# A change to a kernel

A Trainium2 kernel in raw Bass. Each change is traced through the code before it is run; then its result is given, and at the end why.

## The inputs

From the reference program:

~~~python
kernel_name = 'mk_decoder_preln_d1_seqx_r8_c416c8'
~~~

The reference program's inputs, by name, type and shape:

~~~text
x: float32 [64, 64, 128]
ctx_1024: float32 [64, 64, 128]
mask_BxSxS2_if1: int32 [64, 64, 64]
L0_attn_wq: float32 [128, 128]
L0_attn_bq: float32 [128]
L0_attn_wk: float32 [128, 128]
L0_attn_bk: float32 [128]
L0_attn_wv: float32 [128, 128]
L0_attn_bv: float32 [128]
L0_attn_wo: float32 [128, 128]
L0_attn_bo: float32 [128]
L0_xattn_qw: float32 [128, 128]
L0_xattn_qb: float32 [128]
L0_xattn_kw: float32 [128, 128]
L0_xattn_kb: float32 [128]
L0_xattn_vw: float32 [128, 128]
L0_xattn_vb: float32 [128]
L0_xattn_ow: float32 [128, 128]
L0_xattn_ob: float32 [128]
L0_ffn_centroids: float32 [8, 128]
L0_ffn_ln_g: float32 [8, 128]
L0_ffn_ln_b: float32 [8, 128]
L0_ffn_w1: float32 [8, 512, 128]
L0_ffn_b1: float32 [8, 512]
L0_ffn_w2: float32 [8, 128, 512]
L0_ffn_b2: float32 [8, 128]
~~~

## The kernel

This version passes the check below. Parts that the changes do not touch are left out, as marked.

~~~python
import concourse.bass as bass
from concourse import mybir
from contextlib import ExitStack
B, S, D, H = 64, 64, 128, 16
HD = D // H
E, F = 8, 512
P = 128
T = B * S
NT = T // P
CHUNK = 512
UNITS = CHUNK // P
SEQS = CHUNK // S
NCH = T // CHUNK
GROUPS = 4
GH = H // GROUPS
PAIRS = H // 2
STK = 96
FC = F // P
FT = 40
EPS = 1e-5
MASKED = -2.0 ** 40
SCALE = HD ** -0.5
WCOLS = F + F + FC + D
PH = 4
ITERS = NCH // 2
C_ID, C_TRI, C_COS, C_SIN = 0, 128, 256, 320
C_MASK = 384
C_RANK = 388
C_SEG = 396
C_IOTA = C_SEG + E * NT
C_END = C_IOTA + FT
(WQ, WQR, WK, WKR, WV, WO, XQ, XK, XV, XO) = range(10)
def decoder_layer(nc, x, ctx_in, mask_q, mask_k, wts, bias_cols, bv_cols, bo_rows, consts, centro, ln_g, ln_b,
                  w1t, w2t, b1c, b2, out):
    f32, f16, bf16, i32 = mybir.dt.float32, mybir.dt.float16, mybir.dt.bfloat16, mybir.dt.int32
    ALU, ACT, AX = mybir.AluOpType, mybir.ActivationFunctionType, mybir.AxisListType
    es = ExitStack()
    with es:
        def sb(name, shape, dt=f32):
            return es.enter_context(nc.sbuf_tensor(name, shape, dt))
        def sem(name):
            return es.enter_context(nc.semaphore(name))
        xs_dram = nc.dram_tensor("sorted_in", (FT * P, D), f32, kind="Internal").ap()
        ys_dram = nc.dram_tensor("sorted_out", (FT * P, D), f32, kind="Internal").ap()
        cst = sb("cst", [P, C_END])
# ... lines 46 to 73 left out
        kbd = [m[0:STK, :].rearrange("p (g b s t) -> p g b s t", g=GROUPS, b=SEQS, s=GH) for m in kbd_mem]
# ... lines 75 to 96 left out
        def late_sb(i, *dims):
            size = 1
            for d in dims:
                size *= d
            got, late[i] = late[i][:, 0:size], late[i][:, size:]
            return got if len(dims) == 1 else got.rearrange("p (a b) -> p a b", a=dims[0])
# ... lines 103 to 135 left out
        bank = [es.enter_context(nc.psum_tensor(f"bank{i}", [P, 512], f32)) for i in range(8)]
# ... lines 137 to 146 left out
        p_mm, p_read = sem("p_mm"), [sem("p_read0"), sem("p_read1")]
        rope_ok, hi_ok, lo_ok = sem("rope_ok"), sem("hi_ok"), sem("lo_ok")
        kbd_ok = sem("kbd_ok")
        a_mm, mx_ok, b_mm, exp_ok, pv_mm = sem("a_mm"), sem("mx_ok"), sem("b_mm"), sem("exp_ok"), sem("pv_mm")
# ... lines 151 to 167 left out
        FU = 8
        wflat = wpack[:, :, :].rearrange("p e c -> p (e c)")
        START = 1
        EXP0, PV0 = 2, 4
        XT0, RELU0, Y0 = 2, 2, 4
        STEPS_SELF = [[[], []], [["T"], ["K", "Kr"]], [["Q", "Qr"], ["L", "SK0", "SK1", "SK2", "SK3"]],
                      [["A", "SQ0", "SQ1", "SQ2", "SQ3"], ["V0", "V1"]]]
        STEPS_CROSS = [[[], []], [["T", "C"], ["K"]], [["Q"], ["SK0", "SK1", "SK2", "SK3"]],
                       [["SQ0", "SQ1", "SQ2", "SQ3"], ["V0", "V1"]]]
        SELF_ITEMS = [n for step in STEPS_SELF for part in step for n in part]
        CROSS_ITEMS = [n for step in STEPS_CROSS for part in step for n in part]
        def items(k):
            return SELF_ITEMS if k % PH < 2 else CROSS_ITEMS
        def step_items(k, u, after):
            return (STEPS_SELF if k % PH < 2 else STEPS_CROSS)[u][after]
        BODY_USES = 2 * len(SELF_ITEMS) + 2 * len(CROSS_ITEMS)
        def finish_place(it, k, name):
            if isinstance(it, int) and it == ITERS - 1:
                return PH, {"L": "T", "A": "K"}[name] if k < PH else {"L": "Kr", "A": "Q"}[name]
            return k + 1, name
        def finished(it, k):
            return it * 2 + (k - 2)
        def place(k, item):
            return sum(len(items(j)) for j in range(k)) + items(k).index(item)
        def pbank(k, item):
            return place(k, item) % 2
        def written(it, k, item):
            return it * BODY_USES + (place(k, item) + 1)
        def earlier_read(it, k, item):
            return it * (BODY_USES // 2) + place(k, item) // 2
        def read_out(it, k, item):
            return it * (BODY_USES // 2) + (place(k, item) // 2 + 1)
        block = es.enter_context(nc.Block())
        @block.sync
        def _(sp):
            def load_x(row, k):
                sp.dma_start(xin[k % 2][:, :, :],
                             x[bass.ds(row, CHUNK), :].rearrange("(u p) d -> p u d", p=P)).then_inc(x_in[k % 2], 16)
            def load_ctx(row, k):
                sp.dma_start(cin[k % 2][:, :, :],
                             ctx_in[bass.ds(row, CHUNK), :].rearrange("(u p) d -> p u d", p=P)).then_inc(c_in[k % 2], 16)
            def load_masks(row, k):
                for side, m in enumerate((mask_q, mask_k)):
                    sp.dma_start(mraw[k % 2][:, side, :, :],
                                 m[bass.ds(row, CHUNK), :].rearrange("(u p) s -> p u s", p=P)).then_inc(m_in[k % 2], 16)
            sp.dma_start(cst[:, :], consts).then_inc(w_in, 16)
            load_x(0 * CHUNK, 0)
            sp.dma_start(w[:, :, :], wts.rearrange("n i o -> i n o")).then_inc(w_in, 16)
# ... lines 216 to 246 left out
            def load_tile(tile, r):
                row = sp.snap(tile * P)
                expert = sp.value_load(et[0:1, bass.ds(tile, 1)], min_val=0, max_val=E - 1)
                col = sp.snap(expert * WCOLS)
                sp.dma_start(xt[r][:, :], xs_dram[bass.ds(row, P), :]).then_inc(xt_in[r], 16)
                sp.dma_start(wb[r][:, :], wflat[:, bass.ds(col, WCOLS)]).then_inc(wb_in[r], 16)
            def store_and_load(i, last):
                for j in range(FU):
                    sp.wait_ge(y_ok, i * FU + (j + 1 + Y0))
                    sp.dma_start(ys_dram[bass.ts(i * FU + j, P), :], yt[j % 4][:, :]).then_inc(yt_out[j % 4], 16)
                    if not (last and j + 4 >= FU):
                        load_tile(i * FU + (j + 4), j % 4)
# ... lines 259 to 269 left out
        def _(pe):
            def item(it, k, name):
                if name in "LA":
                    if k > PH - 1:
                        (transpose_rows if name == "L" else affinity)(it, k - 1)
                    else:
                        pe.wait_ge(p_read[pbank(k, name)], earlier_read(it, k, name))
                        pe.sem_inc(p_read[pbank(k, name)], 1)
                        pe.wait_ge(p_mm, written(it, k, name) - 1)
# ... lines 279 to 281 left out
                if place(k, name) > 1 or k > 0:
                    pe.wait_ge(p_read[pbank(k, name)], earlier_read(it, k, name))
                self_attn = k % PH < 2
                src = xnT if self_attn else cxT
# ... lines 286 to 293 left out
                elif name[0] == "S":
# ... lines 295 to 298 left out
                    for hl, halves in enumerate((phi[part], plo[part])):
                        last = nc.tensor.matmul(bk[0:STK, :], sel16[:, part, hl, g, :], halves[:, :], start=hl == 0, stop=hl == 1)
                elif name in ("V0", "V1"):
                    for j in range(4):
                        seq = 4 * int(name[1]) + j
                        last = nc.tensor.matmul(bk[:, j * D:(j + 1) * D], src[:, seq, :, :].rearrange("p a s -> p (a s)"),
                                                w[:, WV if self_attn else XV, :], start=True, stop=True)
                else:
                    if name == "K":
                        for n in ("T",) if self_attn else ("T", "C"):
                            pe.wait_ge(p_read[pbank(k, n)], read_out(it, k, n))
                    wi = {"Q": WQ, "Qr": WQR, "K": WK, "Kr": WKR}[name] if self_attn else {"Q": XQ, "K": XK}[name]
                    last = nc.tensor.matmul(bk[:, :].rearrange("p (b s) -> p b s", b=SEQS), w[:, wi, :], (xnT if name[0] == "Q" else src)[:, :, 0, :], start=True, stop=True)
                last.then_inc(p_mm, 1)
            UB = PH * UNITS
            def bank_for(it, k, name):
                kk, nm = finish_place(it, k, name)
                pe.wait_ge(p_read[pbank(kk, nm)], earlier_read(it, kk, nm))
                return bankP[pbank(kk, nm)]
            def transpose_rows(it, k):
                bk = bank_for(it, k, "L")
                pe.wait_ge(xl_ok, finished(it, k))
                for u in range(UNITS):
                    last = nc.tensor.transpose(bk[:, u * P:(u + 1) * P], xl[:, u, :], ident)
                last.then_inc(p_mm, 1)
            def affinity(it, k):
                bk = bank_for(it, k, "A")
                kl, nl = finish_place(it, k, "L")
                pe.wait_ge(p_read[pbank(kl, nl)], read_out(it, kl, nl))
                for u in range(UNITS):
                    last = nc.tensor.matmul(bk[:, u * E:(u + 1) * E], xlT[:, u, :], cT[:, :], start=True, stop=True)
                last.then_inc(p_mm, 1)
            def scores(it, k, u):
                par = k % 2
                if u == 0 and k % PH > 1:
                    pe.wait_ge(madd_ok, it * 2 + (k - 1))
                if u == 0:
                    pe.wait_ge(kbd_ok, it * (PH * GH) + (k + 1) * GH)
                    for name in ("SQ2", "SQ3"):
                        pe.wait_ge(p_read[pbank(k, name)], read_out(it, k, name))
                for h in range(2):
                    if k > 0 or u > 0:
                        pe.wait_ge(mx_ok, it * 2 * UB + (2 * (k * UNITS + u) - 1 + h))
                    cross = k % PH > 1
                    if cross:
                        nc.tensor.matmul(bankA[h][:, :], idb[:, :], madd[par][:, 0, u, :].unsqueeze(1).broadcast_to([P, 8, S]),
                                         start=True, stop=False, skip_group_check=True)
                    for gl in range(2):
                        g = 2 * h + gl
                        for b in range(2):
                            tok = slice(u * P + b * S, u * P + (b + 1) * S)
                            last = nc.tensor.matmul(
                                bankA[h][b * S:(b + 1) * S, gl * 256:(gl + 1) * 256], qs[par][:, g, tok],
                                kbd[par][:, g, 2 * u + b, :, :].rearrange("p s t -> p (s t)"), start=not cross, stop=True, skip_group_check=cross)
                    last.then_inc(a_mm, 1)
            def scores_t(it, k, u, b):
                par = k % 2
                if b == 0:
                    pe.wait_ge(mx_ok, it * 2 * UB + 2 * (k * UNITS + u + 1))
                pe.wait_ge(exp_ok, it * 2 * UB + (2 * (k * UNITS + u) + b - 1 + EXP0))
                tok = slice(u * P + b * S, u * P + (b + 1) * S)
                for pr in range(PAIRS):
                    for t in range(2):
                        nc.tensor.matmul(bankB[b][t * S:(t + 1) * S, pr * S:(pr + 1) * S],
                                         mx[u % 2][:, 2 * pr + t:2 * pr + t + 1].broadcast_to([P, S]),
                                         negid[:, b * S:(b + 1) * S], start=(pr == 0), stop=False, skip_group_check=True)
                for pr in range(PAIRS):
                    g, s0 = pr // 2, 2 * (pr % 2)
                    last = nc.tensor.matmul(bankB[b][:, pr * S:(pr + 1) * S], kbd[par][:, g, 2 * u + b, s0:s0 + 2, :].rearrange("p s t -> p (s t)"),
                                            qs[par][:, g, tok], start=False, stop=(pr == PAIRS - 1), skip_group_check=True)
                if k % PH > 1:
                    last = nc.tensor.matmul(bankB[b][:, :], dupid[b][:, :, :].rearrange("p a s -> p (a s)"),
                                            madd[par][:, 1, u, :].unsqueeze(1).broadcast_to([P, PAIRS, S]),
                                            start=False, stop=True, skip_group_check=True)
                last.then_inc(b_mm, 1)
            def attend(it, k, u):
                par = k % 2
                if u == 0:
                    for name in ("V0", "V1"):
                        pe.wait_ge(p_read[pbank(k, name)], read_out(it, k, name))
                pe.wait_ge(on_ok, it * UB + (k * UNITS + u + START))
                for b in range(2):
                    pe.wait_ge(exp_ok, it * 2 * UB + (2 * (k * UNITS + u) + b + 1 + EXP0))
                    for pr in range(PAIRS):
                        last = nc.tensor.matmul(bankO[b * S:(b + 1) * S, pr * 18:(pr + 1) * 18],
# ... lines 384 to 386 left out
            def out_transpose(it, k, u):
                pe.wait_ge(on_ok, it * UB + (k * UNITS + u + 1 + START))
                pe.wait_ge(res_ok, it * UB + (k * UNITS + u + START))
                nc.tensor.transpose(bankY[:, 0:P], on[:, :, :].rearrange("p h d -> p (h d)"), ident).then_inc(ot_mm, 1)
            def out_project(it, k, u):
                pe.wait_ge(ot_ok, it * UB + (k * UNITS + u + 1))
                nc.tensor.matmul(bankY[:, P:2 * P], onT[:, :], w[:, WO if k % PH < 2 else XO, :],
                                 start=True, stop=True).then_inc(wo_mm, 1)
            pe.sem_inc(pv_mm, PV0)
            for s in (ot_mm, b_mm, h_mm):
# ... lines 397 to 414 left out
            last.then_inc(b1_mm, 1)
            def phase(it, k, last=False):
                for u in range(UNITS):
                    ahead = not last
                    scores_t(it, k, u, 0)
                    if k or u:
                        out_transpose(it, *((k, u - 1) if u else (k - 1, UNITS - 1)))
                    scores_t(it, k, u, 1)
                    if k or u:
                        out_project(it, *((k, u - 1) if u else (k - 1, UNITS - 1)))
                    if last and u == 3:
                        affinity(it, k)
                    for name in step_items(k + 1, u, 0) if ahead else ():
                        item(it, k + 1, name)
                    if ahead or u < UNITS - 1:
                        scores(it, k + (u + 1) // UNITS, (u + 1) % UNITS)
                    attend(it, k, u)
                    if last and u == 2:
                        transpose_rows(it, k)
                    for name in step_items(k + 1, u, 1) if ahead else ():
                        item(it, k + 1, name)
# ... lines 436 to 447 left out
            nc.tensor.matmul(bankP[1][:, 0:E * NT], ones[:, :], oh[:, :, :].rearrange("p e t -> p (e t)"),
                             start=True, stop=True).then_inc(rank_mm, 1)
            pe.wait_ge(rank_ok, 1)
            def up_t(i, j):
                pe.wait_ge(xt_in[j % 4], i * (FU // 4 * 16) + (j // 4 + 1) * 16)
                pe.wait_ge(xtT_ok, i * FU + (j - 1 + XT0))
                nc.tensor.transpose(bankA[j % 2][:, 0:P], xt[j % 4][:, :], ident).then_inc(xtT_mm, 1)
            def up(i, j):
                pe.wait_ge(xtT_ok, i * FU + (j + 1 + XT0))
                pe.wait_ge(wb_in[j % 4], i * (FU // 4 * 16) + (j // 4 + 1) * 16)
                pe.wait_ge(relu_act, i * FU + (j - 1 + RELU0))
                pe.wait_ge(relu_dve, i * FU + (j - 1 + Y0))
                for c in range(FC):
                    dst = (bankB, bankP)[c // 2][j % 2]
                    last = nc.tensor.matmul(dst[:, (c % 2) * P:(c % 2 + 1) * P], wb[j % 4][:, c * P:(c + 1) * P], xtT[j % 2][:, :],
                                            start=True, stop=True)
                last.then_inc(h_mm, 1)
            def down(i, j):
                pe.wait_ge(relu_act, i * FU + (j + 1 + RELU0))
                pe.wait_ge(relu_dve, i * FU + (j + 1 + Y0))
                pe.wait_ge(y_ok, i * FU + (j - 1 + Y0))
                dst = (bankO, bankY)[j % 2]
                for c in range(FC):
                    last = nc.tensor.matmul(dst[:, 0:D], hT[j % 2][:, c, :], wb[j % 4][:, F + c * P:F + (c + 1) * P],
                                            start=(c == 0), stop=(c == FC - 1))
                last.then_inc(y_mm, 1)
# ... lines 474 to 483 left out
        def _(act):
            UB = PH * UNITS
# ... lines 486 to 490 left out
            def copy_rows(it, k, name, dst):
                act.wait_ge(p_mm, written(it, k, name))
                nc.scalar.activation(dst[:, :, :, :], bankP[pbank(k, name)][:, :].rearrange("p (b s) -> p b s", b=SEQS)
                                     .unsqueeze(2).broadcast_to([P, SEQS, 2, S]), ACT.Copy).then_inc(p_read[pbank(k, name)], 1)
            def high(it, k, part):
                name = "KQ"[part]
                if k % PH < 2:
                    act.wait_ge(rope_ok, it * 4 + (2 * (k if k < 2 else k - 2) + part + 1))
                    nc.scalar.activation(phi[part][:, :], p32[part][:, :], ACT.Copy).then_inc(hi_ok, 1)
                else:
                    bk = bankP[pbank(k, name)]
                    bias = bcol[:, 5 - part:6 - part]
                    act.wait_ge(p_mm, written(it, k, name))
                    nc.scalar.activation(phi[part][:, :], bk[:, :], ACT.Identity, bias=bias).then_inc(hi_ok, 1)
                    act.wait_ge(lo_ok, it * (PH * 2) + (k * 2 - 1 + part))
                    nc.scalar.activation(p32[part][:, :], bk[:, :], ACT.Identity, bias=bias).then_inc(p_read[pbank(k, name)], 1)
            def values(it, k, name):
                bk, j = bankP[pbank(k, name)], int(name[1])
                if k > 0:
                    act.wait_ge(pv_mm, it * 2 * UB + ((k - 1) * 2 * UNITS + PV0))
                act.wait_ge(p_mm, written(it, k, name))
                src = bk[:, :].rearrange("p (b r t d) -> p b r t d", b=4, r=PAIRS, t=2)
                for t in range(2):
                    half = slice(t * S, (t + 1) * S)
                    ins = nc.scalar.activation(v9[k % 2][half, 4 * j:4 * j + 4, :, t, 0:HD], src[half, :, :, t, :], ACT.Copy)
                ins.then_inc(p_read[pbank(k, name)], 1)
            def stack(it, k, name):
                bk, g = bankP[pbank(k, name)], int(name[2])
                act.wait_ge(p_mm, written(it, k, name))
                nc.scalar.activation((ks if name[1] == "K" else qs[k % 2])[:, g, :], bk[0:STK, :], ACT.Copy)\
                    .then_inc(p_read[pbank(k, name)], 1)
            def copy_rows_t(it, k):
                kk, nm = finish_place(it, k, "L")
                act.wait_ge(p_mm, written(it, kk, nm))
                nc.scalar.activation(xlT[:, :, :].rearrange("p a d -> p (a d)"), bankP[pbank(kk, nm)][:, :], ACT.Copy)\
                    .then_inc(p_read[pbank(kk, nm)], 1)
            def exps(it, k, u, b):
                act.wait_ge(b_mm, it * 2 * UB + (2 * (k * UNITS + u) + b + 1 + START))
                act.wait_ge(pv_mm, it * 2 * UB + (2 * (k * UNITS + u) + b - 3 + PV0))
                nc.scalar.activation(prob[(2 * u + b) % 4][:, :], bankB[b][:, :], ACT.Exp, scale=SCALE).then_inc(exp_ok, 1)
            def copy_out_t(it, k, u):
                act.wait_ge(ot_mm, it * UB + (k * UNITS + u + 1 + START))
                nc.scalar.activation(onT[:, :], bankY[:, 0:P], ACT.Copy).then_inc(ot_ok, 1)
            def prepare(it, k, names):
                for name in names:
                    if name == "T":
                        copy_rows(it, k, name, xnT)
                    elif name == "C":
                        copy_rows(it, k, name, cxT)
                    elif name in ("K", "Q"):
                        high(it, k, 0 if name == "K" else 1)
                    elif name[0] == "S":
                        stack(it, k, name)
                    elif name == "L" and k > PH - 1:
                        copy_rows_t(it, k - 1)
                    elif name in ("V0", "V1"):
                        values(it, k, name)
            act.wait_ge(bo_mm, 1)
            nc.scalar.activation(bo_eff[:, :, :].rearrange("p a d -> p (a d)"), bankY[:, 0:2 * P], ACT.Copy).then_inc(bo_done, 1)
            act.wait_ge(v9_ok, 1)
            prepare(0, 0, items(0))
            def expert_rows(it, k):
                for u in range(UNITS):
                    ins = nc.scalar.activation(
                        xhat[:, bass.ds(it * (2 * UNITS) + ((k - 3) * UNITS + u), 1), :].rearrange("p a d -> p (a d)"),
                        xl[:, u, :], ACT.Copy, scale=r2[:, u:u + 1])
                ins.then_inc(xhat_ok, 1)
            def phase(it, k, last=False):
                for u in range(UNITS):
                    ahead = not last
                    exps(it, k, u, 0)
                    if ahead and u == 2:
                        prepare(it, k + 1, ["K"])
                    if k or u:
                        copy_out_t(it, *((k, u - 1) if u else (k - 1, UNITS - 1)))
                    exps(it, k, u, 1)
                    if last and u == 2:
                        copy_rows_t(it, k)
                    if ahead:
                        prepare(it, k + 1, [n for after in range(2) for n in step_items(k + 1, u, after) if n != "K"])
                    if k > 2 and u == 3:
                        expert_rows(it, k)
            phase(0, 0)
            with act.Fori(0, ITERS - 1) as it:
                for k in range(1, PH + 1):
                    phase(it, k)
            for k in range(1, PH):
                phase(ITERS - 1, k, k == PH - 1)
            copy_out_t(ITERS - 1, PH - 1, UNITS - 1)
            copy_rows_t(ITERS - 1, PH)
            expert_rows(ITERS - 1, PH)
            act.wait_ge(amax_ok, 1)
            nc.scalar.activation(alpha[:, :], amax[:, :], ACT.Exp, scale=-1.0).then_inc(sig_ok, 1)
            with act.Fori(0, FT // FU) as i:
                for j in range(FU):
                    act.wait_ge(xtT_mm, i * FU + (j + 1))
                    act.wait_ge(h_mm, i * FU + (max(j - 1, 0) + START))
                    nc.scalar.activation(xtT[j % 2][:, :], bankA[j % 2][:, 0:P], ACT.Copy).then_inc(xtT_ok, 1)
                    act.wait_ge(h_mm, i * FU + (j + 1 + START))
                    act.wait_ge(y_mm, i * FU + (j - 1 + Y0))
                    for c in range(2):
                        ins = nc.scalar.activation(hT[j % 2][:, c, :], bankB[j % 2][:, c * P:(c + 1) * P], ACT.Relu,
                                                   bias=wb[j % 4][:, 2 * F + c:2 * F + c + 1])
                    ins.then_inc(relu_act, 1)
        @block.vector
        def _(dve):
            UB = PH * UNITS
            for s in [on_ok, res_ok] + yt_out:
                dve.sem_inc(s, START)
            for i in range(2):
                nc.vector.memset(v9[i][:, :, :, :, :], 0.0).then_inc(v9_zero, 1)
            dve.wait_ge(v9_zero, 2)
            for i in range(2):
                for t in range(2):
                    ins = nc.vector.memset(v9[i][t * S:(t + 1) * S, :, :, t, HD], 1.0)
            ins.then_inc(v9_ok, 1)
            nc.vector.memset(sel16[:, :, :, :, :], 0.0).then_inc(sel_zero, 1)
            nc.vector.memset(ones[:, :], 1.0).then_inc(setup_dve, 1)
            dve.wait_ge(w_in, 80)
            nc.vector.tensor_scalar(negid[:, :], ident, -1.0, None, ALU.mult).then_inc(setup_dve, 1)
            nc.vector.tensor_copy(idb[:, :], ident).then_inc(setup_dve, 1)
            for b in range(2):
                for t in range(2):
                    nc.vector.tensor_copy(dupid[b][:, t, :], cst[:, C_ID + b * S:C_ID + (b + 1) * S]).then_inc(setup_dve, 1)
            dve.wait_ge(sel_zero, 1)
            for part, blocks in enumerate((((0, 2), (1,)), ((0, 1), (2,)))):
                for hl in range(2):
                    for blk in blocks[hl]:
                        ins = nc.vector.tensor_copy(sel16[:, part, hl, :, 32 * blk:32 * blk + 32],
                                                    ident.rearrange("p (g r) -> p g r", g=GROUPS))
            ins.then_inc(setup_dve, 1)
            def rows(k, u):
                return (xin if k % PH < 2 else x1)[k % 2][:, u, :]
            def row_stats(it, k, u):
                if k % PH < 2:
                    if u == 0:
                        dve.wait_ge(x_in[k % 2], it * 16 + (k // PH + 1) * 16)
                else:
                    dve.wait_ge(res_ok, it * UB + ((k - 2) * UNITS + u + 1 + START))
                ins = nc.vector.bn_stats(stats[:, u, :], rows(k, u))
                if u == UNITS - 1:
                    ins.then_inc(ln_own, 1)
            def moments(it, k):
                dve.wait_ge(ln_own, it * PH + (k + 1))
                nc.vector.memset(scratch[:, 0:1], 0.0).then_inc(spare, 1)
                for u in range(UNITS):
                    ins = nc.vector.bn_aggr(mv[:, u, :], stats[:, u, :])
                ins.then_inc(ln_stats, 1)
            def norm(it, k):
                if k > 0:
                    dve.wait_ge(p_mm, written(it, k - 1, "T"))
                dve.wait_ge(rstd_ok, it * PH + (k + 1))
                for u in range(UNITS):
                    ins = nc.vector.tensor_scalar(xn[:, u, :], rows(k, u), mv[:, u, 0:1], rstd[:, u:u + 1], ALU.subtract, ALU.mult)
                ins.then_inc(xn_ok, 1)
            def rotate(it, k, name):
                part = 0 if name[0] == "K" else 1
                if name in ("K", "Q") and k > 0:
                    dve.wait_ge(lo_ok, it * (PH * 2) + (2 * k - 1 + part))
                dve.wait_ge(p_mm, written(it, k, name))
                rot = len(name) > 1
                bi = {"Q": 0, "Qr": 1, "K": 2, "Kr": 3}[name]
                col = C_SIN if rot else C_COS
                nc.vector.scalar_tensor_tensor(
                    (t_sin if rot else p32)[part][:, :].rearrange("p (b s) -> p b s", b=SEQS),
                    bankP[pbank(k, name)][:, :].rearrange("p (b s) -> p b s", b=SEQS), bcol[:, bi:bi + 1],
                    cst[:, col:col + S].unsqueeze(1).broadcast_to([P, SEQS, S]), ALU.add, ALU.mult).then_inc(p_read[pbank(k, name)], 1)
            def mask_terms(it, k):
                dve.wait_ge(m_in[k % 2], it * 32 + 32)
                dve.wait_ge(b_mm, it * 2 * UB + ((k - 1) * 2 * UNITS + START))
                nc.vector.tensor_scalar(madd[k % 2][:, :, :, :], mraw[k % 2][:, :, :, :], 0.0, MASKED, ALU.is_equal, ALU.mult)\
                    .then_inc(madd_ok, 1)
            def mask_keys(it, k):
                for name in ("SK2", "SK3"):
                    dve.wait_ge(p_read[pbank(k, name)], read_out(it, k, name))
                if k > 0:
                    dve.wait_ge(b_mm, it * 2 * UB + ((k - 1) * 2 * UNITS + START))
                for s in range(GH):
                    nc.vector.tensor_scalar(kbd[k % 2][:, :, :, s, :], ks[:, :, :].rearrange("p g (b t) -> p g b t", b=SEQS), cst[0:STK, C_MASK + s:C_MASK + s + 1],
                                            None, ALU.mult).then_inc(kbd_ok, 1)
            def maxima(it, k, u):
                if k > 0 or u > 0:
                    dve.wait_ge(b_mm, it * 2 * UB + (2 * (k * UNITS + u) - 2 + START))
                for h in range(2):
                    dve.wait_ge(a_mm, it * 2 * UB + (2 * (k * UNITS + u) + h + 1))
                    nc.vector.tensor_reduce(mx[u % 2][:, 8 * h:8 * h + 8], bankA[h][:, :].rearrange("p (h t) -> p h t", t=S),
                                            AX.X, ALU.max).then_inc(mx_ok, 1)
            def normalise(it, k, u):
                dve.wait_ge(pv_mm, it * 2 * UB + (2 * (k * UNITS + u) + 2 + PV0))
                o9 = bankO[:, 0:H * 9].rearrange("p (h d) -> p h d", h=H)
                nc.vector.reciprocal(rden[:, :], o9[:, :, HD]).then_inc(rden_ok, 1)
                dve.wait_ge(rden_ok, it * UB + (k * UNITS + u + 1))
                dve.wait_ge(ot_mm, it * UB + (k * UNITS + u + START))
                nc.vector.tensor_tensor(on[:, :, :], o9[:, :, 0:HD], rden[:, :].unsqueeze(2).broadcast_to([P, H, HD]),
                                        ALU.mult).then_inc(on_ok, 1)
            def residual(it, k, u):
                dve.wait_ge(wo_mm, it * UB + (k * UNITS + u + 1))
                if u == 0:
                    dve.wait_ge(xb_ok, it * PH + (k + 1))
                if k % PH < 2:
                    dst = x1[k % 2][:, u, :]
                else:
                    dst = x2[:, bass.ds(it * (2 * UNITS) + ((k % 2) * UNITS + u), 1), :].rearrange("p a d -> p (a d)")
                nc.vector.tensor_tensor(dst, bankY[:, P:2 * P], xb[k % 2][:, u, :], ALU.add).then_inc(res_ok, 1)
            for u in range(UNITS):
                row_stats(0, 0, u)
            moments(0, 0)
            norm(0, 0)
            for name in ("K", "Kr", "Q", "Qr"):
                rotate(0, 0, name)
            mask_keys(0, 0)
            maxima(0, 0, 0)
            def out_stats(it, k, u):
                dve.wait_ge(res_ok, it * UB + (k * UNITS + u + 1 + START))
                nc.vector.memset(scratch[:, 1:2], 0.0).then_inc(spare, 1)
                ins = nc.vector.bn_stats(stat3[:, u, :], x2[:, bass.ds(it * (2 * UNITS) + ((k % 2) * UNITS + u), 1), :]
                                         .rearrange("p a d -> p (a d)"))
                if u == UNITS - 1:
                    ins.then_inc(mv3_own, 1)
            def out_moments(it, k):
                dve.wait_ge(mv3_own, finished(it, k))
                nc.vector.memset(scratch[:, 2:3], 0.0).then_inc(spare, 1)
                for u in range(UNITS):
                    ins = nc.vector.bn_aggr(mv3[:, u, :], stat3[:, u, :])
                ins.then_inc(mv3_ok, 1)
            def third_norm(it, k):
                dve.wait_ge(b1_mm, 1)
                dve.wait_ge(scaled, 1)
                dve.wait_ge(xhat_ok, finished(it, k) - 1 + START)
                dve.wait_ge(base_ok, finished(it, k) - 1 + START)
                dve.wait_ge(r_ok, finished(it, k))
                for u in range(UNITS):
                    ins = nc.vector.tensor_scalar(xl[:, u, :], x2[:, bass.ds(it * (2 * UNITS) + ((k - 3) * UNITS + u), 1), :]
                                                  .rearrange("p a d -> p (a d)"), mv3[:, u, 0:1], r1[:, u:u + 1],
                                                  ALU.subtract, ALU.mult)
                ins.then_inc(xl_ok, 1)
            def copy_affinity(it, k):
                kk, nm = finish_place(it, k, "A")
                dve.wait_ge(p_mm, written(it, kk, nm))
                nc.vector.tensor_copy(aff[:, bass.ds(it * (2 * UNITS) + (k - 3) * UNITS, UNITS), :],
                                      bankP[pbank(kk, nm)][:, 0:UNITS * E].rearrange("p (u e) -> p u e", e=E))\
                    .then_inc(p_read[pbank(kk, nm)], 1)
            def finish_unit(it, pk, pu):
                residual(it, pk, pu)
                if pk % PH < 2:
                    row_stats(it, pk + 2, pu)
                else:
                    out_stats(it, pk, pu)
            def phase(it, k, last=False):
                for u in range(UNITS):
                    ahead = not last
                    if k or u:
                        finish_unit(it, *((k, u - 1) if u else (k - 1, UNITS - 1)))
                    if k > 2 and u == 3:
                        copy_affinity(it, k)
                    if ahead:
                        if u == 0:
                            if (k + 1) % PH < 2:
                                for v in range(UNITS):
                                    row_stats(it, k + 1, v)
                            moments(it, k + 1)
                        if u == 1 and (k + 1) % PH > 1:
                            mask_terms(it, k + 1)
                        if u == 2 and (k + 1) % PH < 2:
                            rotate(it, k + 1, "Q")
                            rotate(it, k + 1, "Qr")
                        if u == UNITS - 1:
                            mask_keys(it, k + 1)
                    if k > 2 and u == 0:
                        out_moments(it, k)
                    if ahead or u < UNITS - 1:
                        maxima(it, k + (u + 1) // UNITS, (u + 1) % UNITS)
                    if k > 2 and u == 2:
                        third_norm(it, k)
                    normalise(it, k, u)
                    if ahead:
                        if u == 0:
                            norm(it, k + 1)
                        if u == 1 and (k + 1) % PH < 2:
                            rotate(it, k + 1, "K")
                            rotate(it, k + 1, "Kr")
            phase(0, 0)
            with dve.Fori(0, ITERS - 1) as it:
                for k in range(1, PH + 1):
                    phase(it, k)
            for k in range(1, PH):
                phase(ITERS - 1, k, k == PH - 1)
            finish_unit(ITERS - 1, PH - 1, UNITS - 1)
            out_moments(ITERS - 1, PH)
            third_norm(ITERS - 1, PH)
            copy_affinity(ITERS - 1, PH)
            step = [0]
            def chained(ins):
                step[0] += 1
                ins.then_inc(route, 1)
                dve.wait_ge(route, step[0])
            kk, nm = finish_place(ITERS - 1, PH, "A")
            dve.wait_ge(p_read[pbank(kk, nm)], read_out(ITERS - 1, kk, nm))
            nc.vector.tensor_reduce(amax[:, :], aff[:, :, :], AX.X, ALU.max).then_inc(amax_ok, 1)
            dve.wait_ge(amax_ok, 1)
            chained(nc.vector.tensor_tensor(eq[:, :, :], aff[:, :, :], amax[:, :].unsqueeze(2).broadcast_to([P, NT, E]), ALU.is_ge))
            chained(nc.vector.tensor_tensor(eq[:, :, :], eq[:, :, :], cst[:, C_RANK:C_RANK + E].unsqueeze(1).broadcast_to([P, NT, E]),
                                            ALU.mult))
            chained(nc.vector.tensor_reduce(sel[:, :], eq[:, :, :], AX.X, ALU.max))
            nc.vector.tensor_tensor(oh[:, :, :], sel[:, :].unsqueeze(1).broadcast_to([P, E, NT]),
                                    cst[:, C_RANK:C_RANK + E].unsqueeze(2).broadcast_to([P, E, NT]), ALU.is_equal).then_inc(oh_ok, 1)
            dve.wait_ge(rank_mm, 1)
            nc.vector.tensor_copy(pre[:, :, :].rearrange("p e t -> p (e t)"), bankP[0][:, 0:E * NT])
            chained(nc.vector.tensor_copy(tot[:, :, :].rearrange("p e t -> p (e t)"), bankP[1][:, 0:E * NT]))
            chained(nc.vector.tensor_tensor_scan(inc[:, :, :].rearrange("p e t -> p (e t)"), cst[:, C_SEG:C_SEG + E * NT],
                                                 tot[:, :, :].rearrange("p e t -> p (e t)"), 0.0, ALU.mult, ALU.add))
            chained(nc.vector.tensor_scalar(gt[:, :], cst[:, C_IOTA:C_IOTA + NT], float(P), None, ALU.mult))
            chained(nc.vector.tensor_tensor(gt2[:, :, :], inc[:, :, NT - 1].unsqueeze(2).broadcast_to([P, E, NT]),
                                            gt[:, :].unsqueeze(1).broadcast_to([P, E, NT]), ALU.is_gt))
            chained(nc.vector.tensor_reduce(ntile[:, :], gt2[:, :, :], AX.X, ALU.add))
            chained(nc.vector.tensor_tensor_scan(tinc[:, :], ones[:, 0:E], ntile[:, :], 0.0, ALU.mult, ALU.add))
            chained(nc.vector.tensor_tensor(texc[:, :], tinc[:, :], ntile[:, :], ALU.subtract))
            chained(nc.vector.tensor_tensor(inc[:, :, :], inc[:, :, :], tot[:, :, :], ALU.subtract))
            chained(nc.vector.tensor_tensor(inc[:, :, :], inc[:, :, :], pre[:, :, :], ALU.add))
            chained(nc.vector.scalar_tensor_tensor(inc[:, :, :], texc[:, :].unsqueeze(2).broadcast_to([P, E, NT]), float(P),
                                                   inc[:, :, :], ALU.mult, ALU.add))
            chained(nc.vector.tensor_tensor(inc[:, :, :], inc[:, :, :], oh[:, :, :], ALU.mult))
            chained(nc.vector.tensor_reduce(posf[:, :], inc[:, :, :].rearrange("p e t -> p t e"), AX.X, ALU.add))
            nc.vector.tensor_copy(pos[:, :], posf[:, :]).then_inc(rank_ok, 1)
            chained(nc.vector.tensor_tensor(geq[:, :, :], cst[:, C_IOTA:C_IOTA + FT].unsqueeze(2).broadcast_to([P, FT, E]),
                                            tinc[:, :].unsqueeze(1).broadcast_to([P, FT, E]), ALU.is_ge))
            chained(nc.vector.tensor_reduce(etf[:, :], geq[:, :, :], AX.X, ALU.add))
# ... lines 818 to 826 left out
            def hidden(i, j):
                dve.wait_ge(h_mm, i * FU + (j + 1 + START))
                dve.wait_ge(y_mm, i * FU + (j - 1 + Y0))
                for c in range(2, FC):
                    ins = nc.vector.tensor_scalar(hT[j % 2][:, c, :], bankP[j % 2][:, (c - 2) * P:(c - 1) * P],
                                                  wb[j % 4][:, 2 * F + c:2 * F + c + 1], 0.0, ALU.add, ALU.max)
                ins.then_inc(relu_dve, 1)
            def result(i, j):
                dve.wait_ge(y_mm, i * FU + (j + 1 + Y0))
                dve.wait_ge(yt_out[j % 4], i * (FU // 4 * 16) + (j // 4 * 16 + START))
                nc.vector.tensor_tensor(yt[j % 4][:, :], (bankO, bankY)[j % 2][:, 0:D], wb[j % 4][:, 2 * F + FC:WCOLS],
                                        ALU.add).then_inc(y_ok, 1)
            with dve.Fori(0, FT // FU) as i:
# ... lines 840 to 843 left out
                result(i, FU - 1)
            dve.wait_ge(base_ok, NCH + START)
            for t in range(NT):
                dve.wait_ge(yg_in[t // 4], 64)
                nc.vector.scalar_tensor_tensor(x2[:, t, :], xhat[:, t, :], alpha[:, t:t + 1], x2[:, t, :],
                                               ALU.mult, ALU.add).then_inc(out_ok, 1)
        @block.gpsimd
        def _(pool):
            UB = PH * UNITS
# ... lines 853 to 860 left out
            def rows(k):
                return (xin if k % PH < 2 else x1)[k % 2]
            def prepare_rows(it, k):
                pool.wait_ge(ln_stats, it * PH + (k + 1))
                if k > 0:
                    pool.wait_ge(xn_ok, it * PH + k)
                nc.gpsimd.tensor_tensor(ve[:, :], mv[:, :, 1], eps_col[:, :], ALU.add).then_inc(rstd_own, 1)
                pool.wait_ge(rstd_own, it * PH + (k + 1))
                nc.gpsimd.tensor_tensor(rstd[:, :], ve[:, :], minus_half[:, 0:UNITS], ALU.pow).then_inc(rstd_ok, 1)
                if k > 0:
                    pool.wait_ge(res_ok, it * UB + ((k - 1) * UNITS + START))
                nc.gpsimd.tensor_tensor(xb[k % 2][:, :, :], rows(k)[:, :, :],
                                        bo_eff[:, (k % PH) // 2, :].unsqueeze(1).broadcast_to([P, UNITS, D]),
                                        ALU.add).then_inc(xb_ok, 1)
            def low(it, k, part):
                name = "KQ"[part]
                if k % PH < 2:
                    pool.wait_ge(p_read[pbank(k, name + "r")], read_out(it, k, name + "r"))
                    if k > 0:
                        pool.wait_ge(lo_ok, it * (PH * 2) + (k * 2 - 1 + part))
                    nc.gpsimd.tensor_tensor(p32[part][:, :], p32[part][:, :], t_sin[part][:, :], ALU.add).then_inc(rope_ok, 1)
                    pool.wait_ge(hi_ok, it * (PH * 2) + (k * 2 + part + 1))
                else:
                    pool.wait_ge(p_read[pbank(k, name)], read_out(it, k, name))
                nc.gpsimd.tensor_tensor(plo[part][:, :], p32[part][:, :], phi[part][:, :], ALU.subtract).then_inc(lo_ok, 1)
            pool.wait_ge(bo_done, 1)
# ... lines 887 to 893 left out
            def deviations(it, k):
                count = [(k - 3) * 5]
                def chained(ins):
                    count[0] += 1
                    ins.then_inc(r_own, 1)
                    pool.wait_ge(r_own, it * 10 + count[0])
                pool.wait_ge(mv3_ok, finished(it, k))
# ... lines 901 to 904 left out
                chained(nc.gpsimd.tensor_tensor(rtmp[:, :], rtmp[:, :], eps_col[:, :], ALU.add))
                pool.wait_ge(xhat_ok, finished(it, k) - 1 + START)
                nc.gpsimd.tensor_tensor(r2[:, :], rtmp[:, :], minus_half[:, :], ALU.pow).then_inc(r_ok, 1)
            def add_rows(it, k):
                pool.wait_ge(xl_ok, finished(it, k))
                part = x2[:, bass.ds(it * (2 * UNITS) + (k - 3) * UNITS, UNITS), :]
                nc.gpsimd.tensor_tensor(part, part, xl[:, :, :], ALU.add).then_inc(base_ok, 1)
            def phase(it, k, last=False):
                if not last:
                    prepare_rows(it, k + 1)
                if k > 2:
                    deviations(it, k)
                if not last:
                    low(it, k + 1, 0)
                    low(it, k + 1, 1)
                if k > 2:
                    add_rows(it, k)
# ... lines 922 to 929 left out
            add_rows(ITERS - 1, PH)
            pool.wait_ge(xhat_ok, NCH + START)
            pool.wait_ge(rank_ok, 1)
            for t in range(NT):
# ... lines 934 to 936 left out
            for r in range(4):
                pool.wait_ge(yt_out[r], FT // 4 * 16 + START)
            for t in range(NT):
                pool.indirect_dma_start(xhat[:, t, :], None, ys_dram, bass.IndirectOffsetOnAxis(ap=pos[:, t:t + 1], axis=0))\
                    .then_inc(yg_in[t // 4], 16)
def kernel(**inputs):
# ... lines 943 to 959 left out
    consts[:, C_COS:C_COS + S] = np.tile(np.cos(emb).T, (H, 1))
    consts[:, C_SIN:C_SIN + S] = np.tile((np.sin(emb) * sign).T, (H, 1))
# ... lines 962 to 977 left out
    for name, value in arrays.items():
        feed[f"in_{name}"] = np.ascontiguousarray(value)
        args.append(nc.dram_tensor(f"in_{name}", value.shape, mybir.dt.from_np(value.dtype), kind="ExternalInput").ap())
    out = nc.dram_tensor("out", (T, D), mybir.dt.float32, kind="ExternalOutput").ap()
# ... lines 982 to 985 left out
~~~

## The check

Each version is built for the chip and then run in the instruction-level simulator with its race detector on. The run must end, and the outputs must be finite and agree with the reference within bounds. A version can fail by a data race, a semaphore race, a deadlock, NaN or inf, wrong values, a read of memory that it has not written, or a refusal by the build. The simulator fills memory that was never written with NaN and refuses most reads of bytes that still belong to an earlier tile.

## Change 1, to the kernel above

~~~diff
--- before.py
+++ after.py
@@ -332,8 +332,9 @@
                 par = k % 2
                 if u == 0 and k % PH > 1:
                     pe.wait_ge(madd_ok, it * 2 + (k - 1))
+                if u < 2:
+                    pe.wait_ge(kbd_ok, it * (PH * 2) + (2 * k + u + 1))
                 if u == 0:
-                    pe.wait_ge(kbd_ok, it * (PH * GH) + (k + 1) * GH)
                     for name in ("SQ2", "SQ3"):
                         pe.wait_ge(p_read[pbank(k, name)], read_out(it, k, name))
                 for h in range(2):
@@ -567,9 +568,11 @@
                     if last and u == 2:
                         copy_rows_t(it, k)
                     if ahead:
-                        prepare(it, k + 1, [n for after in range(2) for n in step_items(k + 1, u, after) if n != "K"])
+                        prepare(it, k + 1, [n for n in step_items(k + 1, u, 0) if n != "K"])
                     if k > 2 and u == 3:
                         expert_rows(it, k)
+                    if ahead:
+                        prepare(it, k + 1, [n for n in step_items(k + 1, u, 1) if n != "K"])
             phase(0, 0)
             with act.Fori(0, ITERS - 1) as it:
                 for k in range(1, PH + 1):
@@ -660,14 +663,18 @@
                 dve.wait_ge(b_mm, it * 2 * UB + ((k - 1) * 2 * UNITS + START))
                 nc.vector.tensor_scalar(madd[k % 2][:, :, :, :], mraw[k % 2][:, :, :, :], 0.0, MASKED, ALU.is_equal, ALU.mult)\
                     .then_inc(madd_ok, 1)
-            def mask_keys(it, k):
-                for name in ("SK2", "SK3"):
-                    dve.wait_ge(p_read[pbank(k, name)], read_out(it, k, name))
-                if k > 0:
-                    dve.wait_ge(b_mm, it * 2 * UB + ((k - 1) * 2 * UNITS + START))
+            def mask_keys(it, k, rest):
+                if not rest:
+                    for name in ("SK2", "SK3"):
+                        dve.wait_ge(p_read[pbank(k, name)], read_out(it, k, name))
+                    if k > 0:
+                        dve.wait_ge(b_mm, it * 2 * UB + ((k - 1) * 2 * UNITS + START))
+                seqs = slice(2, SEQS) if rest else slice(0, 2)
                 for s in range(GH):
-                    nc.vector.tensor_scalar(kbd[k % 2][:, :, :, s, :], ks[:, :, :].rearrange("p g (b t) -> p g b t", b=SEQS), cst[0:STK, C_MASK + s:C_MASK + s + 1],
-                                            None, ALU.mult).then_inc(kbd_ok, 1)
+                    ins = nc.vector.tensor_scalar(kbd[k % 2][:, :, seqs, s, :],
+                                                  ks[:, :, :].rearrange("p g (b t) -> p g b t", b=SEQS)[:, :, seqs, :],
+                                                  cst[0:STK, C_MASK + s:C_MASK + s + 1], None, ALU.mult)
+                ins.then_inc(kbd_ok, 1)
             def maxima(it, k, u):
                 if k > 0 or u > 0:
                     dve.wait_ge(b_mm, it * 2 * UB + (2 * (k * UNITS + u) - 2 + START))
@@ -698,7 +705,8 @@
             norm(0, 0)
             for name in ("K", "Kr", "Q", "Qr"):
                 rotate(0, 0, name)
-            mask_keys(0, 0)
+            mask_keys(0, 0, False)
+            mask_keys(0, 0, True)
             maxima(0, 0, 0)
             def out_stats(it, k, u):
                 dve.wait_ge(res_ok, it * UB + (k * UNITS + u + 1 + START))
@@ -730,8 +738,7 @@
                 nc.vector.tensor_copy(aff[:, bass.ds(it * (2 * UNITS) + (k - 3) * UNITS, UNITS), :],
                                       bankP[pbank(kk, nm)][:, 0:UNITS * E].rearrange("p (u e) -> p u e", e=E))\
                     .then_inc(p_read[pbank(kk, nm)], 1)
-            def finish_unit(it, pk, pu):
-                residual(it, pk, pu)
+            def stats_unit(it, pk, pu):
                 if pk % PH < 2:
                     row_stats(it, pk + 2, pu)
                 else:
@@ -739,43 +746,50 @@
             def phase(it, k, last=False):
                 for u in range(UNITS):
                     ahead = not last
+                    pk, pu = (k, u - 1) if u else (k - 1, UNITS - 1)
                     if k or u:
-                        finish_unit(it, *((k, u - 1) if u else (k - 1, UNITS - 1)))
+                        residual(it, pk, pu)
                     if k > 2 and u == 3:
                         copy_affinity(it, k)
-                    if ahead:
-                        if u == 0:
-                            if (k + 1) % PH < 2:
-                                for v in range(UNITS):
-                                    row_stats(it, k + 1, v)
-                            moments(it, k + 1)
-                        if u == 1 and (k + 1) % PH > 1:
-                            mask_terms(it, k + 1)
-                        if u == 2 and (k + 1) % PH < 2:
-                            rotate(it, k + 1, "Q")
-                            rotate(it, k + 1, "Qr")
-                        if u == UNITS - 1:
-                            mask_keys(it, k + 1)
+                    if ahead and u == 2 and (k + 1) % PH < 2:
+                        rotate(it, k + 1, "Q")
+                        rotate(it, k + 1, "Qr")
+                    if ahead and u == UNITS - 1:
+                        mask_keys(it, k + 1, False)
+                    if ahead or u < UNITS - 1:
+                        maxima(it, k + (u + 1) // UNITS, (u + 1) % UNITS)
+                    if k or u:
+                        stats_unit(it, pk, pu)
+                    if ahead and u == 0:
+                        moments(it, k + 1)
+                    normalise(it, k, u)
                     if k > 2 and u == 0:
                         out_moments(it, k)
-                    if ahead or u < UNITS - 1:
-                        maxima(it, k + (u + 1) // UNITS, (u + 1) % UNITS)
                     if k > 2 and u == 2:
                         third_norm(it, k)
-                    normalise(it, k, u)
                     if ahead:
                         if u == 0:
                             norm(it, k + 1)
                         if u == 1 and (k + 1) % PH < 2:
                             rotate(it, k + 1, "K")
                             rotate(it, k + 1, "Kr")
+                        if u == 1 and (k + 1) % PH > 1:
+                            mask_terms(it, k + 1)
+                        if u == 2 and (k + 2) % PH < 2:
+                            for v in range(UNITS):
+                                row_stats(it, k + 2, v)
+                        if u == UNITS - 1:
+                            mask_keys(it, k + 1, True)
+            for u in range(UNITS):
+                row_stats(0, 1, u)
             phase(0, 0)
             with dve.Fori(0, ITERS - 1) as it:
                 for k in range(1, PH + 1):
                     phase(it, k)
             for k in range(1, PH):
                 phase(ITERS - 1, k, k == PH - 1)
-            finish_unit(ITERS - 1, PH - 1, UNITS - 1)
+            residual(ITERS - 1, PH - 1, UNITS - 1)
+            stats_unit(ITERS - 1, PH - 1, UNITS - 1)
             out_moments(ITERS - 1, PH)
             third_norm(ITERS - 1, PH)
             copy_affinity(ITERS - 1, PH)
~~~

### Trace

1. The diff, in order.
 - PE `scores`: the `kbd_ok` wait changes from one at u == 0, `it * (PH * GH) + (k + 1) * GH`, to two at u < 2, `it * (PH * 2) + (2 * k + u + 1)`.
 - ACT `phase`: step-1 items of the next phase are prepared after `expert_rows` instead of before. Touches `bankP`, `p_read`, `v9`, `xhat`.
 - DVE `mask_keys`: split by `rest` into sequences 0..1 and 2..7; one `kbd_ok` increment per half. Buffers `kbd`, `ks`.
 - DVE prologue: both halves for phase 0.
 - `finish_unit` becomes `residual` plus `stats_unit`.
 - DVE `phase`: `maxima` moves before the statistics; `out_moments`, `third_norm` and `mask_terms` move after `normalise`; the layer-1 `row_stats` move from phase k for k+1 at u == 0 to phase k for k+2 at u == 2. Touches `stats`, `x_in`, `ln_own`, `mv`.
 - Before `phase(0, 0)`: `row_stats(0, 1, u)`. The tail calls the two split functions.

2. `kbd_ok` counts. Each phase now gives 2 increments. For k = 0, u = 0 the wait is 1 and u = 1 waits for 2. For it = 0, k = 4 the waits are 9 and 10, matching five phases of two. At it = 1, k = 1 the waits are 11 and 12, after phases 0..4 gave 10. The numbering continues across the loop.

3. Does a PE read reach `kbd` sequences not yet written? `scores` reads `kbd[par][:, g, 2 * u + b, :, :]`. u = 0 reads sequences 0 and 1, the first half; u = 1 reads 2 and 3, after the second wait; u = 2 and 3 follow in PE order. `scores_t(it, k, u, b)` comes after `scores` of the same u. Only the last of four DVE writes carries the increment. The Trainium skill calls VectorE's queue strict FIFO, with an instruction starting after the pipe empties, so the last completion covers the earlier three. Closed.

4. Can ACT overwrite `ks` while the late half still reads it? The late half for k+1 runs at the end of u = 3 in phase k. ACT's next `stack` into `ks` (for k+2) is prepared in phase k+1 at u = 2, after `exps(it, k+1, 2, 0)`, which needs `b_mm` from `scores_t(k+1, 2, 0)`. PE issues that after `scores(k+1, 1)`, which waits for the second `kbd_ok` increment. Ordered. The overwrite of `kbd[k % 2]` in the late half follows the `b_mm` wait of the early half on the same engine.

5. ACT reordering. For u = 3, step 0 holds "A" and the SQ items, step 1 holds V0 and V1. `expert_rows` now precedes `values`. It reads `xl` and `r2`; `copy_rows_t` ran earlier, at u = 2, after a `p_mm` that follows `xl_ok`, and `third_norm` raised that after `r_ok`. `expert_rows` itself blocks on nothing printed, so `values` is only delayed. "L" at u = 2 is in step 1, still before u = 3. Closed.

6. `mask_terms` moved to the end of u = 1. It waits for `m_in` and an old `b_mm`. PE needs `madd_ok` only at `scores(k + 1, 0)`, issued at u = 3 of phase k. No cycle results.

7. `out_moments` and `third_norm` after `normalise`. `normalise(k, 2)` needs `attend(k, 2)`; PE issues `transpose_rows`, which needs `xl_ok`, only after that attend. In POOL, `deviations` precedes `low`, so `r_ok` is not behind this step. No cycle is seen.

8. The single buffer `stats[:, u, :]`. Does an early `row_stats` overwrite statistics still wanted? Prologue: `moments(0, 0)` reads, then `row_stats(0, 1, u)` writes, making `ln_own` 2; `moments(0, 1)` in phase 0 waits for 2. Phase 0, u = 1..3 then writes entries for k = 2, and phase 1, u = 0 the fourth, before `moments(0, 2)`. Phase 1, u = 1..3 and phase 2, u = 0 write those for k = 3, then `moments(it, 3)`. Phase 2, u = 2 writes k = 4, read by `moments(it, 4)` at phase 3, u = 0. Phase 3, u = 2 writes k = 5, read at phase 4, u = 0. Phase 4, u = 1 starts k = 6. The buffer use is consistent.

9. The `x_in` wait of the moved `row_stats`. The lines are `if u == 2 and (k + 2) % PH < 2:` and `dve.wait_ge(x_in[k % 2], it * 16 + (k // PH + 1) * 16)`.
 - First loop trip, it = 0, k = 2: the call is `row_stats(0, 4, 0)`, waiting for `x_in[0] >= 32`, the second chunk of that parity.
 - it = 2, k = 2: 2 * 16 + 32 = 64, the fourth chunk.
 - After the loop: `for k in range(1, PH): phase(ITERS - 1, k, k == PH - 1)`, with it = 3 and k = 1, 2, 3. `last` is true only for k = 3.

10. Is the guard `ahead` enough in the tail? At it = 3, k = 2, `ahead` is true, u = 2 gives (2 + 2) % 4 = 0 < 2, and `row_stats(3, 4, 0)` is issued. It waits for `x_in[0] >= 3 * 16 + 2 * 16 = 80`. T = 4096, CHUNK = 512, NCH = 8 and ITERS = 4, so even-parity `x_in[0]` covers four chunks, 64 in all. A fifth would start at row 8 * 512 = 4096, past the end of `x`.

11. Did the kernel before the change ever need 80? Its calls were under `(k + 1) % PH < 2` with `ahead`. In the tail, k = 1 and 2 give 2 and 3, and k = 3 is last. Its highest need was 64, from it = 2, k = 3. The SP loop lines for later loads are left out, but the printed `load_x` adds 16 per 512-row chunk and only four even chunks exist.

12. The consequence: DVE stops in the tail before `normalise(3, 2, 3)` and before `mask_keys` for phase 3. PE's `scores(3, 0)` of the tail waits for `kbd_ok` 3 * 8 + 7 = 31, which never arrives, while 30 were given. ACT and POOL stall behind them.

13. Remaining places. `residual` keeps its `wo_mm` and `xb_ok` waits; `stats_unit` follows it and still waits for `res_ok`. New operands are slices of existing SBUF tensors with 96 partitions and legal VectorE forms. No allocation grows.

14. Forecast: the early half and late half of the key masks, the ACT order and the `stats` reuse hold. The one fault is certain on every schedule: the two-phases-ahead row statistics reach, in the final iteration, for a ninth chunk that has no load. The vector engine should wait for 80 on a semaphore that ends at 64, and the run should hang.

Verdict before the run: it deadlocks (chance of passing: 3 in 100).

### Result

The version deadlocked.

~~~text
DeadlockException: Deadlock detected!
simulate(): machine quiescent with 17 timeline(s) still parked — deadlock:
  core 0 I-155: parked on SemWait { wait: SyncWait { sync_type: semaphore, id: 159, ant_name: Some("scattered"), wait_mode: sem_ge_imm, wait_value: Some(512), wait_reg: None }, receive_overhead_ns: 0 }
  core 0 I-3788: parked on SemWait { wait: SyncWait { sync_type: semaphore, id: 130, ant_name: Some("kbd_ok"), wait_mode: sem_ge_imm, wait_value: Some(31), wait_reg: None }, receive_overhead_ns: 12 }
  core 0 I-5184: parked on SemWait { wait: SyncWait { sync_type: semaphore, id: 124, ant_name: Some("p_mm"), wait_mode: sem_ge_imm, wait_value: Some(247), wait_reg: None }, receive_overhead_ns: 8 }
  core 0 I-6290: parked on SemWait { wait: SyncWait { sync_type: semaphore, id: 101, ant_name: Some("x_in0"), wait_mode: sem_ge_imm, wait_value: Some(80), wait_reg: None }, receive_overhead_ns: 7 }
  core 0 I-6886: parked on SemWait { wait: SyncWait { sync_type: semaphore, id: 145, ant_name: Some("mv3_ok"), wait_mode: sem_ge_imm, wait_value: Some(7), wait_reg: None }, receive_overhead_ns: 35 }
[cut]
~~~

## Trying a fix

Step 10 found it: I-6290 is parked on `x_in0` at 80, the wait of `row_stats(3, 4, 0)`, while four even chunks give 64. I-3788's `kbd_ok` 31 is step 12's consequence. The message is cut. `ahead` covers one phase; this call needs a guard for two.

~~~diff
--- before.py
+++ after.py
@@ -776,5 +776,5 @@
                         if u == 1 and (k + 1) % PH > 1:
                             mask_terms(it, k + 1)
-                        if u == 2 and (k + 2) % PH < 2:
+                        if u == 2 and (k + 2) % PH < 2 and not (isinstance(it, int) and it == ITERS - 1):
                             for v in range(UNITS):
                                 row_stats(it, k + 2, v)
~~~

Only the tail passes the integer `ITERS - 1` with these phases, so only the call for the missing ninth chunk disappears. Loop trips keep theirs, whose highest waits are 64 on both parities. The skipped statistics had no reader, because phase 3 of the tail calls no `moments`, so no `ln_own` count is lost. The loop trips had already finished before the hang. The remaining risk is a race or a fault in the tail that the hang hid. Chance of passing: 90 in 100.

The patched version passed the check.

The run confirms that leaving out the four unread `row_stats(3, 4, v)` calls ends the hang, and that the check finds no other fault in the tail; the patched version was not run on a chip. The fault is cured: no wait is loosened, no order is added, and the change gives up nothing, since every loop trip keeps its early statistics. The total of 64 rested on left-out load lines. The printed lines show no other place to mend.

## Why change 1 failed

A wait for at least a count ends only if the increments that can ever arrive reach that count; this follows from the code. Before the change the call served the next phase, so `ahead` and `(k + 1) % PH < 2` kept it out of the tail. Serving the phase after next outran that guard. A chip would hang too (not run): the Trainium skill lists unsatisfiable semaphore waits as a cause of hangs.

The trace in hindsight. The forecast was right, and by the true cause. Steps 9 and 10 decided it, and step 12 foresaw the stall that followed. Step 3 is false in "an instruction starting after the pipe empties": the Trainium skill's page on VectorE says that a next operation that is not held starts earlier. Its FIFO claim stands, and the patched version keeps the single increment on the last of the four writes. Steps 10 and 11 rested on left-out SP load lines; the parked wait bears out that 80 never comes. Steps 5 and 7 rest partly on left-out lines, such as those in `deviations`; the patched version leaves those moves as they are and passes the simulator, which settles nothing about a chip.

To carry over. When a call that waits for a count is moved to an earlier phase, rerun its guard in the peeled last iteration and compare the wait's value with the total that all increments can reach.
